# A change to a kernel

A Trainium2 kernel in raw Bass. Each change is traced through the code before it is run; then its result is given, and at the end why.

## The inputs

The reference program's inputs, by name, type and shape:

~~~text
x: float32 [32, 32, 256]
ctx_1024: float32 [32, 257, 256]
mask_1x1xSxS2_fk1: float32 [1, 1, 32, 257]
L0_xattn_Wq: float32 [256, 256]
L0_xattn_bq: float32 [256]
L0_xattn_Wk: float32 [256, 256]
L0_xattn_bk: float32 [256]
L0_xattn_Wv: float32 [256, 256]
L0_xattn_bv: float32 [256]
L0_xattn_Wo: float32 [256, 256]
L0_xattn_bo: float32 [256]
L0_attn_Wqkv: float32 [256, 768]
L0_attn_conv_w: float32 [256, 16, 4]
L0_attn_conv_b: float32 [256]
L0_attn_null_k: float32 [1, 1, 256]
L0_attn_null_v: float32 [1, 1, 256]
L0_attn_W_out: float32 [256, 256]
L0_attn_b_out: float32 [256]
L0_ffn_router_w: float32 [8, 256]
L0_ffn_w1: float32 [8, 1024, 256]
L0_ffn_b1: float32 [8, 1024]
L0_ffn_w2: float32 [8, 256, 1024]
L0_ffn_b2: float32 [8, 256]
L1_xattn_Wq: float32 [256, 256]
L1_xattn_Wk: float32 [256, 256]
L1_xattn_Wv: float32 [256, 256]
L1_xattn_Wo: float32 [256, 256]
L1_xattn_q_norm_w: float32 [16]
L1_xattn_k_norm_w: float32 [16]
L1_ffn_w_gate: float32 [256, 8]
L1_ffn_w1: float32 [8, 256, 512]
L1_ffn_w3: float32 [8, 256, 512]
L1_ffn_w2: float32 [8, 512, 256]
~~~

## The kernel

This version passes the check below. Parts that the changes do not touch are left out, as marked.

~~~python
from contextlib import ExitStack
import concourse.bass as bass
import numpy as np
from concourse import mybir
F32 = mybir.dt.float32
U32 = mybir.dt.uint32
I32 = mybir.dt.int32
ALU = mybir.AluOpType
ACT = mybir.ActivationFunctionType
AX_X = mybir.AxisListType.X
P = 128
B, T, D = 32, 32, 256
S = 257
NH, HD = 16, 16
KC = D // P
NT = B * T // P
QB = P // T
# ... lines 18 to 21 left out
TOK = B * T
E_ = 8
H0, H1 = 1024, 512
TOPK = 2
EB = 4
NTILE = (TOPK * TOK + E_ * (P - 1)) // P
ROUNDS = -(-NTILE // EB)
LAST = NTILE - (ROUNDS - 1) * EB
assert LAST > 1
CF = 4
NKEY = T // CF + 1
# ... lines 33 to 37 left out
C_CS, C_BD, C_KEEP, C_EVEN, C_RQ, C_RK = 178, 1202, 1458, 1586, 1588, 1620
C_IOTA = C_RK + 32 * (KW2 + 1)
C_TRI, C_ONES = C_IOTA + E_, C_IOTA + E_ + P
C_THR = C_ONES + P
C_TILE = C_THR + NT
# ... lines 43 to 49 stand in the diff
NVEC = 14
def shape_constants():
    c = np.zeros((P, NCONST), np.float32)
    p = np.arange(P)
    c[:, C_IDENT:C_IDENT + P] = np.eye(P)
# ... lines 55 to 60 stand in the diff
    d = np.arange(D)
    turn = (np.outer(d, d) % D) * (2 * np.pi / D)
    cs = np.concatenate([np.cos(turn), np.sin(turn)], 1).reshape(KC, P, 2 * D)
    c[:, C_CS:C_CS + KC * 2 * D] = cs.transpose(1, 0, 2).reshape(P, -1)
    turn = (np.outer(p % T, p % T) % T) * (2 * np.pi / T)
    mine = (p[:, None] // T == p[None] // T)
    c[:, C_BD:C_BD + P] = np.cos(turn) * mine
    c[:, C_BD + P:C_BD + 2 * P] = -np.sin(turn) * mine
    q = (p % T)[:, None]
    c[:, C_KEEP:C_KEEP + P] = (p[:, None] // T == p[None] // T) & (p[:, None] <= p[None])
    def rope(pos, theta):
        freqs = np.float32(theta) ** (-np.arange(0, HD, 2, dtype=np.float32) / np.float32(HD))
        ang = pos.astype(np.float32)[:, None] * freqs[None]
        return np.concatenate([np.cos(ang), np.cos(ang), -np.sin(ang), np.sin(ang)], 1) * HD ** 0.5
    c[:, C_RQ:C_RQ + 32] = rope(p % T, 32.0)
# ... lines 76 to 101 left out
def perceiver_block(nc, io, out):
    ctx = ExitStack()
    with ctx:
        def sb(name, shape, dt=F32):
            return ctx.enter_context(nc.sbuf_tensor(name, shape, dt))
# ... lines 107 to 111 left out
        const = sb("const", [P, NCONST])
        vec = sb("vec", [P, NVEC])
        ident = const[:, C_IDENT:C_IDENT + P]
        x = sb("x", [P, NT, D])
        xn = sb("xn", [P, NT, D])
# ... lines 117 to 141 left out
            def take(self, *shape):
                n = int(np.prod(shape))
                v = arena[:, self.at:self.at + n]
                self.at += n
                assert self.at <= 26000, self.at
                if len(shape) == 1:
                    return v
                names = "abcd"[:len(shape)]
                return v.rearrange(f"p ({' '.join(names)}) -> p {' '.join(names)}",
                                   **{m: s for m, s in zip(names, shape)})
# ... lines 152 to 166 left out
        zeroed = sem("zeroed")
        blank = sem("blank")
        gathered = [sem(f"gathered{h}") for h in range(2)]
# ... lines 170 to 179 left out
        xs = [Signals(sem, f"cross{l}_") for l in range(2)]
        selfs = [Signals(sem, f"self{l}_") for l in range(2)]
        ms = Signals(sem, "experts_")
        OF = [len(range(k, NTILE, EB)) for k in range(EB)]
        ar = Arena()
        ctxb = [ar.take(KC, QS) for _ in range(2)]
        dctx = [ar.take(KC, QB, LASTKEY) for _ in range(2)]
        ktb = [ar.take(KC, S) for _ in range(2)]
        vb = [ar.take(KW2, D) for _ in range(2)]
        kraw = [[ar.take(KW2, D) for _ in range(QB)] for _ in range(2)]
        ksq = [ar.take(KW2, D) for _ in range(2)]
        kn = [ar.take(KW2, D) for _ in range(2)]
        krope = [ar.take(KW2, D) for _ in range(2)]
        ka = ar.take(KW2, D)
        kb = ar.take(KW2, D)
        lraw, lsq = ar.take(D), ar.take(D)
        kss = ar.take(QB * KW2, NH)
        kr = ar.take(QB * KW2, NH)
        lss, lr = ar.take(NH), ar.take(NH)
        assert ar.at < 21024
        probT = [ar.take(KW2, 4, P) for _ in range(2)]
        parts_of = ar.take(P)
# ... lines 202 to 209 stand in the diff
        rowsum = [xsmall[:, 8 + 4 * i:12 + 4 * i] for i in range(2)]
        rcp = [xsmall[:, 16 + 4 * i:20 + 4 * i] for i in range(2)]
        rowmax = [xsmall[:, 24 + 4 * i:28 + 4 * i] for i in range(2)]
        root_v = sb("root_v", [P, NT * NH])
        root_t = sb("root_t", [P, NT * NH])
        root_y = sb("root_y", [P, NT * NH], I32)
        qss = root_t
        qr = sb("qr", [P, NT * NH])
        rope_q = ropew[:, 0:32]
        KEYS_AHEAD = (2, 8)
# ... lines 220 to 226 stand in the diff
            pair = (n + c - k2) // 2 if isinstance(n, int) else it + (k + c - k2) // 2
            return n + c, k2, (j + by) % QB, pair
        def there(n):
            return not isinstance(n, int) or 0 <= n < NT
        def batch(n, j):
# ... lines 232 to 237 left out
        ar = Arena()
        kT = ar.take(KC, TOK)
        vT = ar.take(KC, TOK)
# ... lines 241 to 249 left out
        av = [ar.take(NH, HD) for _ in range(2)]
        avT = [ar.take(KC, P) for _ in range(2)]
        aft = [ar.take(2 * D) for _ in range(2)]
        KG = HG * KQ
        ar = Arena()
        xpad = ar.take(NT, NH, PAD)
        xpadT = ar.take(GH, TOK)
        gram = [[ar.take(GH, P) for _ in range(2)] for _ in range(4)]
        gout = [ar.take(GH, P) for _ in range(2)]
        mixed = [ar.take(NH, HD) for _ in range(2)]
        keep = const[:, C_KEEP:C_KEEP + P]
        ar = Arena()
        HC = (H0 // P, H1 // P)
        EW = (KC * H0 + H0 // P * D, 2 * KC * H1 + H1 // P * D)
        ew = [ar.take(max(EW)) for _ in range(EB)]
# ... lines 265 to 275 stand in the diff
        used = [sb(f"used{i}", [P, 2 * E_]) for i in range(4)]
        more_than = sb("more_than", [P, E_, NT])
        slot_base = sb("place", [P, NT, E_])
        picked = sb("picked", [P, NT, E_])
        slotf = sb("slotf", [P, TOPK, NT])
        slot = sb("slot", [P, TOPK, NT], U32)
# ... lines 282 to 289 stand in the diff
        lg = sb("lg", [P, NT, E_])
        pr = sb("pr", [P, NT, E_])
        top = sb("top", [P, NT, 8])
        topi = sb("topi", [P, NT, 8], U32)
        topf = sb("topf", [P, NT, 8])
        gsm = sb("gsm", [P, 4, NT])
# ... lines 296 to 301 left out
        def _(sp):
            sp.dma_start(x[:, :, :], io["x"].rearrange("(t p) d -> p t d", p=P)).then_inc(x_loaded, 16)
            sp.dma_start(const[:, :], io["const"]).then_inc(const_loaded, 16)
            sp.dma_start(vec[:, :], io["vec"]).then_inc(const_loaded, 16)
            def cross_weights(l):
                for dst, src in ((wq[l], "q"), (wkv[l], "kv"), (wo[l], "o")):
                    sp.dma_start(dst[:, :, :], io[f"w{l}{src}"].rearrange("(c p) n -> p c n", p=P)).then_inc(wx_loaded[l], 16)
            cross_weights(0)
            def load_ctx(l, k, n):
                sp.dma_start(ctxb[k], io["ctxT"].rearrange("(c p) n -> p c n", p=P)[:, :, bass.ds(n * QS, QS)])\
                  .then_inc(xs[l][f"ctx{k}"], 16)
            def cross_loads(l):
                load_ctx(l, 0, 0)
                load_ctx(l, 1, 1)
                if l == 0:
                    for c in range(KC):
                        sp.dma_start(ctxl[:, c, :], io["ctxT"].rearrange("(c p) (b s) -> c p b s", p=P, s=S)[c, :, :, LASTKEY],
                                     allow_slow_non_contiguous=True)\
                          .then_inc(lastkeys_loaded, 16)
                    for h in range(QB):
                        sp.dma_start(negmask[T * h:T * h + T, :], io["mask"]).then_inc(mask_loaded, 16)
                    sp.dma_start(bo_bc[:, :], io["bo"]).then_inc(mask_loaded, 16)
                    sp.dma_start(wqkv[:, :, :], io["wqkv"].rearrange("(c p) n -> p c n", p=P)).then_inc(wa_loaded, 16)
                    sp.dma_start(wout[:, :, :], io["wout"].rearrange("(c p) n -> p c n", p=P)).then_inc(wa_loaded, 16)
# ... lines 326 to 331 stand in the diff
                        sp.wait_ge(xs[l]["dc"], (2 * it + k - 1) * QB)
                        load_ctx(l, k, 2 * it + k)
            def expert_traffic(l):
                q = ms
                base = l * NTILE
                def weights(m, k):
                    e = sp.value_load(tile_expert[0:1, bass.ds(m, 1)], min_val=0, max_val=E_ - 1)
                    sp.dma_start(ew[k][:, 0:EW[l]], io[f"ew{l}"][:, bass.ds(e * EW[l], EW[l])]).then_inc(q[f"w{k}"], 16)
                    if l == 0:
# ... lines 341 to 349 stand in the diff
                sp.wait_ge(scattered, 16 * TOPK * NT * (l + 1))
                for k in range(EB):
# ... lines 352 to 369 stand in the diff
            sp.dma_start(rw1[:, :, :], io["rw1"].rearrange("(c p) n -> p c n", p=P)).then_inc(weights_in, 16)
# ... lines 371 to 381 stand in the diff
        def after(eng, sem, value):
            if not isinstance(value, int) or value > 0:
                eng.wait_ge(sem, value)
        def slots(eng, slot, first, last=None):
            for s in range(first, 0 if last is None else last):
                slot(s // QB, s // QB % 2, s % QB, None)
            if last is not None:
                return
            for k in range(2):
                for j in range(QB):
                    slot(k, k, j, None)
            with eng.Fori(1, NT // 2 - 1) as it:
                for k in range(2):
                    for j in range(QB):
                        slot(2 * it + k, k, j, it)
            for k in range(2):
                for j in range(QB):
                    slot(NT - 2 + k, k, j, None)
# ... lines 400 to 407 left out
        def tiles(eng, body):
            for k in range(EB):
                body(k, k, 0, 2)
            with eng.Fori(1, ROUNDS - 1) as it:
                for k in range(EB):
                    body(EB * it + k, k, it, 2)
            for k in range(LAST):
                body(NTILE - LAST + k, k, ROUNDS - 1, min(2, LAST - 1 - k))
        @block.tensor
        def _(pe):
            mm = nc.tensor.matmul
            def turn_xn(s):
                if s == 0:
                    pe.wait_ge(const_loaded, 32)
                for b in range(4):
                    pe.wait_ge(ln_norm, 8 * s + 2 * b + 2)
# ... lines 424 to 430 stand in the diff
                def last_values():
                    pe.wait_ge(lastkeys_loaded, 16 * KC)
                    for m in range(KC):
# ... lines 434 to 441 left out
                def turn_last_keys():
                    pe.wait_ge(q["lastkeys"], 5)
                    for c in range(KC):
                        ins = nc.tensor.transpose(bank[5][:, c * B:c * B + B], lraw[0:B, c * P:c * P + P], ident[0:B, 0:B])
                    ins.then_inc(q["lastkeys"], 1)
                def emptied_before(n, k, j, w, kind):
                    b = batch(n, j)
                    n2, _, j2, _ = ahead(n, k, j, 0, TURN_AHEAD)
                    n3, _, j3, _ = ahead(n, k, j, 0, KEYS_AHEAD[l])
                    if kind == "values" and there(n3):
                        pe.wait_ge(q["kc"], KW2 * batch(n3, j3) + w + 1)
                    elif kind != "turned" and l == 1 and there(n2):
                        pe.wait_ge(q["tc"], KW2 * batch(n2, j2) + w + 1)
# ... lines 455 to 458 left out
                def keys(n, k, j, it, w):
# ... lines 460 to 472 left out
                def turn_keys(n, k, j, it, w):
# ... lines 474 to 477 left out
                    pe.wait_ge(q["krope"], batch(n2, j2) + 1)
# ... lines 479 to 481 left out
                def values(n, k, j, it, w):
# ... lines 483 to 492 left out
                    pe.wait_ge(q["dc"], batch(n2, j2) + 1)
# ... lines 494 to 528 left out
                def weigh(n, k, j, it):
# ... lines 530 to 544 left out
                    for i in range(4):
                        ins = mm(bank[5][32 * i:32 * i + 32, P:2 * P], rcp[j % 2][:, i:i + 1].to_broadcast([P, 32]), ident,
                                 start=True, stop=True)
                    ins.then_inc(q["pvw"], 1)
                def project(n, k, j):
                    if j != OUT_SLOT or (isinstance(n, int) and n == 0):
                        return
                    output(n - 1, k ^ 1)
# ... lines 553 to 559 stand in the diff
                def second_slot(n, k, j, it):
                    scores(n, k, j, it)
                    turn_keys(n, k, j, it, 0)
                    turn_keys(n, k, j, it, 1)
                    turns(n, k, j, it, 0)
                    keys(n, k, j, it, 0)
                    turns(n, k, j, it, 1)
                    if there(n):
                        project(n, k, j)
                    keys(n, k, j, it, 1)
# ... lines 570 to 572 left out
                def slot(n, k, j, it):
# ... lines 574 to 648 left out
            def self_short():
# ... lines 650 to 684 left out
                def weigh(n):
                    pe.wait_ge(q["ptc"], n + 1)
                    pe.wait_ge(q["vbd"], min(n + 2, NT))
                    for a in range(2 * HG):
                        at, end = HG * HD * a, min(HG * HD * (a + 1), D)
# ... lines 690 to 746 left out
            def self_gram():
# ... lines 748 to 778 left out
                def turn_back(n):
                    pe.wait_ge(q["outc"], n + 1)
# ... lines 781 to 794 left out
            def experts(l, s):
                q = ms
                base = l * NTILE
# ... lines 798 to 821 left out
                def turn(m, k, it):
# ... lines 823 to 826 left out
                    ins.then_inc(q["xst"], 1)
                def hidden(m, k, it):
                    pe.wait_ge(q["xsc"], base + m + 1)
                    pe.wait_ge(q[f"w{k}"], (32 if l == 0 else 16) * (2 * l * OF[k] + it + 1))
                    for half in range(2):
# ... lines 832 to 835 left out
                        for i in range(4):
                            for c in range(KC):
                                at = c * H0 + (4 * half + i) * P if l == 0 else half * KC * H1 + c * H1 + i * P
# ... lines 839 to 841 left out
                def lower(m, k):
                    pe.wait_ge(q["upc"], 2 * base + (2 if l == 0 else 1) * (m + 1))
                    after(pe, q["dnc"], base + m - 1)
                    for i in range(nh):
                        at = EW[l] - nh * D + i * D
                        ins = mm(bank[4 + k % 2][:, 0:D], eh[k % 2][:, i, :], ew[k][:, at:at + D], start=(i == 0), stop=(i == nh - 1))
                    ins.then_inc(q["dnw"], 1)
# ... lines 849 to 874 left out
        def _(act):
# ... lines 876 to 885 left out
            def cross(l, early=False):
# ... lines 887 to 896 left out
                def keys(n, k, j, it, w):
# ... lines 898 to 976 left out
                def slot(n, k, j, it):
# ... lines 978 to 996 left out
                elif early:
                    last_values()
                    act.wait_ge(q["lastkeys"], 2)
                    A(lsq[0:B, :], lraw[0:B, :], ACT.Square).then_inc(q["lastkeys"], 1)
                    slots(act, slot, -KEYS_AHEAD[l], 1 - EARLY)
                else:
                    qsq = outT.rearrange("p c n -> p (c n)").rearrange("p (t d) -> p t d", t=NT)
                    for t in range(NT):
                        act.wait_ge(q["qw"], t + 1)
                        A(qsq[:, t, :], bank[4 + t % 2][:, 0:D], ACT.Square)
                        A(xn[:, t, :], bank[4 + t % 2][:, 0:D], copy).then_inc(q["qc"], 1)
# ... lines 1008 to 1022 left out
            def self_short():
# ... lines 1024 to 1028 left out
                def compressed(kind, c):
                    act.wait_ge(q["cvw"], KC * kind + c + 1)
# ... lines 1031 to 1074 left out
            def self_gram():
# ... lines 1076 to 1089 left out
                def weighed(n):
                    act.wait_ge(q["pvw"], n + 1)
                    after(act, q["backw"], n - 1)
                    A(gout[n % 2].rearrange("p r q -> p (r q)"), bank[2][:, :], copy).then_inc(q["outc"], 1)
# ... lines 1094 to 1102 left out
            def experts(l):
                q = ms
                base = l * NTILE
# ... lines 1106 to 1108 left out
                else:
                    act.wait_ge(routed, ROUTED[l]["less_max"])
                    A(gsm[:, 1, :], gsm[:, 0, :], ACT.Exp).then_inc(gate_exp, 1)
                def body(m, k, it, more=True):
# ... lines 1113 to 1121 left out
                    else:
                        after(act, q["upc"], 2 * base + m - 1)
                        act.wait_ge(q["upw"], 2 * base + 2 * m + 1)
# ... lines 1125 to 1137 left out
        def _(dve):
            V = nc.vector
            own = Tally(ln_own)
            def mine(ins):
                dve.wait_ge(ln_own, own.inc(ins))
            def stats(t):
                return V.bn_stats(ln_stats[:, t, :], x[:, t, :])
            def ln(s):
# ... lines 1146 to 1155 left out
                V.tensor_scalar(ln_ve[:, :], ln_mv[:, :, 1], 1e-5, None, ALU.add).then_inc(ln_var, 1)
                dve.wait_ge(ln_std, s + 1)
                mine(V.reciprocal(ln_rs[:, :], ln_sd[:, :]))
                for t in range(NT):
# ... lines 1160 to 1165 stand in the diff
            def cross(l, early=False):
                q = xs[l]
                def maxima(n, k, j, it, half):
                    n2, k2, j2, pair = ahead(n, k, j, it, 1)
                    if not there(n2):
                        return
                    b2 = batch(n2, j2)
# ... lines 1173 to 1177 left out
                    two = slice(2 * half, 2 * half + 2)
                    if l == 0:
# ... lines 1180 to 1185 left out
                        V.tensor_scalar(negmax[p][:, two], rowmax[p][:, two], -1.0, None, ALU.mult).then_inc(q["negmax"], 1)
# ... lines 1187 to 1189 left out
                def shares(n, k, j, it):
                    if not there(n):
                        return
                    b, p = batch(n, j), j % 2
# ... lines 1194 to 1196 left out
                def turned(n, k, j, it):
                    if not there(n):
                        return
                    b = batch(n, j)
                    dve.wait_ge(q["turnw"], KW2 * b + 2)
                    after(dve, q["pvw"], b - 1)
                    V.tensor_copy(probT[j % 2][:, 1, :, :].rearrange("p i q -> p (i q)"), bank[4][:, :]).then_inc(q["turnc"], 1)
                def merge(n, k, j):
# ... lines 1205 to 1224 stand in the diff
                    xv = x.rearrange("p t d -> p (t d)")[:, bass.ds(n * D, D)]
                    ins = V.tensor_tensor(xv, xv, bank[5][:, 0:D], ALU.add)
                    if isinstance(n, int) and n == NT - 1:
                        ins.then_inc(x_ready, 1)
# ... lines 1229 to 1231 left out
                    V.bn_stats(ln_stats.rearrange("p t s -> p (t s)")[:, bass.ds(n * 6, 6)],
                               x.rearrange("p t d -> p (t d)")[:, bass.ds(n * D, D)])
                def sums(n, k, j, it):
                    n2, k2, j2, pair = ahead(n, k, j, it, SUMS_AHEAD)
                    if not there(n2):
                        return
                    b2 = batch(n2, j2)
# ... lines 1239 to 1241 left out
                    V.tensor_reduce(kss[:, KW2 * j2:KW2 * j2 + KW2, :].rearrange("p w h -> p (w h)"),
                                    ksq[j2 % 2].rearrange("p w (h d) -> p (w h) d", d=HD), AX_X, ALU.add).then_inc(q["ss"], 1)
# ... lines 1244 to 1253 left out
                def norm(n, k, j, it):
                    n2, k2, j2, pair = ahead(n, k, j, it, NORM_AHEAD)
                    if not there(n2):
                        return
                    b2 = batch(n2, j2)
                    after(dve, q["krope"], b2 - 1)
                    dve.wait_ge(q["kc"], KW2 * b2 + KW2)
                    V.tensor_tensor(kn[j2 % 2].rearrange("p w (h d) -> p (w h) d", d=HD),
                                    kraw[k2][j2].rearrange("p w (h d) -> p (w h) d", d=HD),
                                    kr[:, KW2 * j2:KW2 * j2 + KW2, :].rearrange("p w h -> p (w h)").unsqueeze(2)
                                    .to_broadcast([P, KW2 * NH, HD]), ALU.mult).then_inc(q["kn"], 1)
# ... lines 1265 to 1275 left out
                def queries(half, step):
# ... lines 1277 to 1283 left out
                    if step == 1:
                        dve.wait_ge(q["qc"], 4 * half + 4)
                        mine(V.tensor_reduce(qss[:, 0:nh], h3(q1), AX_X, ALU.add))
                        inv_root(qr[:, 0:nh], qss[:, 0:nh], nh, mine)
                    elif step == 2:
                        mine(V.tensor_tensor(h3(q0), h3(q0), qr[:, 0:nh].unsqueeze(2).to_broadcast([P, nh, HD]), ALU.mult))
                        dve.wait_ge(q["rw"], 1)
                        mine(V.tensor_tensor(h3(q1), h3(q0), bc(rope_q[:, 0:HD], HD), ALU.mult))
                    else:
                        if half:
                            dve.wait_ge(q["qrope"], 1)
                        V.tensor_tensor(h3(q2)[:, :, 0:8], h3(q0)[:, :, 8:16], bc(rope_q[:, HD:HD + 8], 8), ALU.mult)
                        mine(V.tensor_tensor(h3(q2)[:, :, 8:16], h3(q0)[:, :, 0:8], bc(rope_q[:, HD + 8:2 * HD], 8), ALU.mult))
                        V.tensor_tensor(q0, q1, q2, ALU.add).then_inc(q["qrope"], 1)
                def second_slot(n, k, j, it):
# ... lines 1299 to 1306 stand in the diff
                    shares(n, k, j, it)
                    maxima(n, k, j, it, 1)
                    if j == OUT_SLOT and there(n) and not (isinstance(n, int) and n == 0):
                        added(n - 1)
                    turned(n, k, j, it)
                    sums(n, k, j, it)
                    if isinstance(n, int) and n == 0 and j > 0:
                        queries(1, j)
                def slot(n, k, j, it):
                    if l == 1:
# ... lines 1317 to 1324 stand in the diff
                    maxima(n, k, j, it, 1)
                    shares(n, k, j, it)
                    if j == OUT_SLOT and there(n) and not (isinstance(n, int) and n == 0):
                        added(n - 1)
                    turned(n, k, j, it)
                if l == 0:
                    dve.wait_ge(mask_loaded, 16 * (QB + 1))
                    mine(V.tensor_scalar(negmask[:, :], negmask[:, :], -1e9, None, ALU.mult))
                    for t in range(NT):
# ... lines 1334 to 1340 stand in the diff
                    mine(V.tensor_reduce(lss[0:B, :], lsq[0:B, :].rearrange("p (h d) -> p h d", d=HD), AX_X, ALU.add))
# ... lines 1342 to 1356 stand in the diff
                heads = lambda n: sc[n % 2][:, 0:NH, :]
                def values(n):
                    dve.wait_ge(q["vrw"], n + 1)
                    after(dve, q["pvw"], n - 1)
                    V.tensor_tensor(vbd[n % 2][0:KG, :], bank[0][0:KG, 0:D], const[0:KG, C_HEAD:C_HEAD + D], ALU.mult)\
                     .then_inc(q["vbd"], 1)
                def scores(n):
                    dve.wait_ge(q["sw"], n + 1)
                    after(dve, q["ptw"], n - 1)
                    V.tensor_tensor(heads(n).rearrange("p (c h) k -> p c h k", c=KC),
                                    upper[:, 0:KC, 0:8 * KQ].rearrange("p c (h k) -> p c h k", k=KQ),
                                    const[:, C_OWN:C_OWN + KQ].unsqueeze(1).unsqueeze(1).to_broadcast([P, KC, 8, KQ]), ALU.add)\
# ... lines 1369 to 1373 left out
                def sums(n):
# ... lines 1375 to 1377 left out
                def norm(n):
                    dve.wait_ge(q["pvw"], n + 1)
                    after(dve, q["avw"], n - 1)
                    V.tensor_tensor(av[n % 2], bank[0][:, D:2 * D].rearrange("p (h d) -> p h d", d=HD),
                                    srcp[:, :].unsqueeze(2).to_broadcast([P, NH, HD]), ALU.mult).then_inc(q["normed"], 1)
# ... lines 1383 to 1390 left out
                V.scalar_tensor_tensor(x[:, :, :], bank[7][:, 0:D].unsqueeze(1).to_broadcast([P, NT, D]),
                                       const[:, C_FIRST:C_FIRST + 1], x[:, :, :], ALU.mult, ALU.add).then_inc(q["bias"], 1)
                dve.wait_ge(q["bias"], 1)
                for i in range(4):
                    kind, c = divmod(i, 2)
                    first = (kcT[:, c, :, 0:1] if kind == 0 else
                             vcT[:, c, :, :, :].rearrange("p n r (b k) -> p (n r b) k", k=NKEY)[:, :, 0:1])
                    V.tensor_copy(first, vec[:, (V_NK, V_NV)[kind] + c:(V_NK, V_NV)[kind] + c + 1].unsqueeze(1)
                                  .to_broadcast([P, first.shape[1], 1])).then_inc(q["null"], 1)
# ... lines 1400 to 1412 left out
            def self_gram():
# ... lines 1414 to 1420 left out
                def norm(n):
                    dve.wait_ge(q["backw"], n + 1)
                    o = bank[3][:, :].rearrange("p (h e) -> p h e", e=PAD)
                    mine(V.reciprocal(srcp[:, :], o[:, :, HD]))
                    V.tensor_tensor(mixed[n % 2], o[:, :, 0:HD], srcp[:, :].unsqueeze(2).to_broadcast([P, NH, HD]), ALU.mult)\
                     .then_inc(q["normed"], 1)
                    dve.wait_ge(q["normed"], n + 1)
                    finish(V.tensor_tensor(x[:, n, :], x[:, n, :], mixed[n % 2].rearrange("p h d -> p (h d)"), ALU.add),
                           q["xadd"], n)
                    if n < NT - 1:
                        dve.wait_ge(q["xadd"], n + 1)
                        stats(n)
                turned(1)
                for n in range(NT):
                    for g in (0, 2):
                        dve.wait_ge(q["exp"], 4 * n + g + 1)
                        v = gram[g][n % 2]
                        V.tensor_tensor(v, v, keep.unsqueeze(1).to_broadcast([P, GH, P]), ALU.mult).then_inc(q["keptv"], 1)
# ... lines 1439 to 1443 left out
            def experts(l, s):
                q = ms
                base = l * NTILE
# ... lines 1447 to 1454 left out
                b3 = lambda v: v.unsqueeze(2).to_broadcast([P, NT, E_])
                if l == 0:
                    mine(V.tensor_reduce(gsm[:, 0, :], pr[:, :, :], AX_X, ALU.max))
                    V.tensor_tensor(lg[:, :, :], pr[:, :, :], b3(gsm[:, 0, :]), ALU.subtract).then_inc(routed, 1)
                    dve.wait_ge(gate_exp, l + 1)
                    mine(V.tensor_reduce(gsm[:, 0, :], lg[:, :, :], AX_X, ALU.add))
                    mine(V.reciprocal(gsm[:, 1, :], gsm[:, 0, :]))
                    mine(V.tensor_tensor(pr[:, :, :], lg[:, :, :], b3(gsm[:, 1, :]), ALU.mult))
                for t in range(NT):
                    ins = V.max(top[:, t, :], pr[:, t, :])
                mine(ins)
                for t in range(NT):
# ... lines 1467 to 1472 stand in the diff
                    mine(V.reciprocal(gsm[:, 1, :], gsm[:, 0, :]))
                    V.tensor_tensor(gsm[:, 2, :], top[:, :, 0], gsm[:, 1, :], ALU.mult)
                    mine(V.tensor_tensor(gsm[:, 3, :], top[:, :, 1], gsm[:, 1, :], ALU.mult))
                else:
                    V.tensor_tensor(gsm[:, 0, :], top[:, :, 1], top[:, :, 0], ALU.subtract).then_inc(routed, 1)
                    dve.wait_ge(gate_exp, l + 1)
                    mine(V.tensor_scalar(gsm[:, 0, :], gsm[:, 1, :], 1.0, None, ALU.add))
                    mine(V.reciprocal(gsm[:, 2, :], gsm[:, 0, :]))
                    mine(V.tensor_tensor(gsm[:, 3, :], gsm[:, 1, :], gsm[:, 2, :], ALU.mult))
                iota = const[:, C_IOTA:C_IOTA + E_].unsqueeze(1).to_broadcast([P, NT, E_])
                for i in range(TOPK):
                    ins = V.tensor_tensor(onehot[i][:, :, :], iota, b3(topf[:, :, i]), ALU.is_equal)
                mine(ins)
                flat = lambda v: v.rearrange("p t e -> p (t e)")
                V.tensor_tensor(chosen[:, :], flat(onehot[0]), flat(onehot[1]), ALU.add).then_inc(routed, 1)
                if l == 0:
                    V.tensor_tensor(gate[:, :, :], onehot[0][:, :, :], b3(gsm[:, 2, :]), ALU.mult)
                    mine(V.tensor_tensor(lg[:, :, :], onehot[1][:, :, :], b3(gsm[:, 3, :]), ALU.mult))
                    V.tensor_tensor(gate[:, :, :], gate[:, :, :], lg[:, :, :], ALU.add).then_inc(routed, 1)
# ... lines 1492 to 1509 left out
                V.tensor_copy(slot[:, :, :], slotf[:, :, :]).then_inc(routed, 1)
# ... lines 1511 to 1513 left out
                V.tensor_scalar(tile_expert[:, :], tilef[:, :], float(E_ - 1), None, ALU.min).then_inc(routed, 1)
                if l == 0:
# ... lines 1516 to 1518 left out
                    for t in range(NT):
                        dve.wait_ge(q["cwb"], t + 1)
                        V.tensor_tensor(x[:, t, :], x[:, t, :], bank[4 + t % 2][:, 0:D], ALU.add).then_inc(q["cwbc"], 1)
                def turned(m, k):
                    dve.wait_ge(q["xst"], base + m + 1)
                    V.tensor_copy(exT[k % 2].rearrange("p c q -> p (c q)"), bank[0][:, 0:D]).then_inc(q["xsc"], 1)
                def prod(m, k):
                    if l == 1:
                        dve.wait_ge(q["silu"], m + 1)
                        dve.wait_ge(q["upw"], 2 * base + 2 * m + 2)
                        V.tensor_tensor(eh[k % 2][:, 0:nh, :].rearrange("p c q -> p (c q)"), bank[2][:, :], esilu[k % 2],
                                        ALU.mult).then_inc(q["upc"], 1)
                def outputs(m, k, it):
# ... lines 1532 to 1555 stand in the diff
                    if t < NT - 1 and l == 0:
# ... lines 1557 to 1562 stand in the diff
                (lambda: cross(0), self_short, lambda: experts(0, 2),
                 lambda: cross(1), self_gram, lambda: experts(1, 5))[s]()
        @block.gpsimd
        def _(pool):
            G = nc.gpsimd
            own = Tally(pool_own)
            def cross(l):
                q = xs[l]
                def rope(dst, src, r, first, m, sem_name, base):
                    h4 = lambda v: v.rearrange("p w (h d) -> p w h d", d=HD)
                    table = ropew[0:r, 32 + 32 * first:32 + 32 * (first + m)].rearrange("p (w k) -> p w k", k=2 * HD)
                    bc = lambda a, b: table[:, :, a:b].unsqueeze(2).to_broadcast([r, m, NH, b - a])
                    of, turned, straight = h4(src), h4(kb[0:r, 0:m, :]), h4(ka[0:r, 0:m, :])
                    G.tensor_tensor(turned[:, :, :, 0:8], of[:, :, :, 8:16], bc(HD, HD + 8), ALU.mult).then_inc(q["turned"], 1)
                    G.tensor_tensor(turned[:, :, :, 8:16], of[:, :, :, 0:8], bc(HD + 8, 2 * HD), ALU.mult).then_inc(q["turned"], 1)
                    G.tensor_tensor(straight, of, bc(0, HD), ALU.mult).then_inc(q["turned"], 1)
                    pool.wait_ge(q["turned"], 3 * base + 3)
                    G.tensor_tensor(dst, ka[0:r, 0:m, :], kb[0:r, 0:m, :], ALU.add).then_inc(q[sem_name], 1)
# ... lines 1581 to 1589 left out
                def last_column(n, k, j, it):
# ... lines 1591 to 1595 left out
                    G.tensor_copy(ktb[j2 % 2][:, :, LASTKEY:S], klast[:, :, bass.ds(b2, 1)]).then_inc(q["kl"], 1)
                def differ(n, k, j, it):
# ... lines 1598 to 1604 left out
                    G.tensor_tensor(dctx[k2][:, :, j2, :], of[:, :, 0:LASTKEY],
                                    of[:, :, LASTKEY:S].to_broadcast([P, KC, LASTKEY]), ALU.subtract).then_inc(q["dc"], 1)
                def spread(n, k, c):
                    after(pool, q["scores"], QB * (n - 1))
                    G.tensor_tensor(xq[k][:, c, :, :, :],
# ... lines 1610 to 1612 left out
                                    ALU.mult).then_inc(q["qbd"], 1)
                def slot(n, k, j, it):
# ... lines 1615 to 1626 left out
                else:
# ... lines 1628 to 1637 left out
                    G.memset(mark[:, :], 0.0).then_inc(q["rw"], 1)
# ... lines 1639 to 1652 left out
            def self_short():
# ... lines 1654 to 1658 left out
                G.memset(mark[:, :], 0.0).then_inc(blanked, 1)
                pool.wait_ge(wa_loaded, 48)
                G.tensor_tensor(bdw.rearrange("p a (h o) -> p a h o", o=HD),
                                cw[:, :, :].unsqueeze(2).to_broadcast([P, KC * CF, 8, HD]),
                                const[:, C_HM1:C_HM1 + 8].unsqueeze(1).unsqueeze(3).to_broadcast([P, KC * CF, 8, HD]),
                                ALU.mult).then_inc(q["bdw"], 1)
# ... lines 1665 to 1673 left out
            def self_gram():
# ... lines 1675 to 1677 left out
                own.inc(G.memset(xpad[:, :, :, HD + 1:PAD], 0.0))
                pool.wait_ge(pool_own, own.n)
                G.memset(mark[:, :], 0.0).then_inc(q["pads"], 1)
                for n in range(NT):
                    for g in (1, 3):
                        pool.wait_ge(q["exp"], 4 * n + g + 1)
                        v = gram[g][n % 2]
                        G.tensor_tensor(v, v, keep.unsqueeze(1).to_broadcast([P, GH, P]), ALU.mult).then_inc(q["keptg"], 1)
            def experts(l, s):
                q = ms
                base = l * NTILE
                pool.wait_ge(zeroed, 32)
                pool.wait_ge(routed, ROUTED[l]["slots"])
                pool.wait_ge(ln_norm, NT * (s + 1))
# ... lines 1692 to 1705 stand in the diff
            cross(1)
            self_gram()
            experts(1, 5)
def kernel(**inputs):
    import concourse.bacc as _bacc
    from concourse.bass_utils import run_bass_kernel_spmd as _run
    a = {k: np.asarray(v) for k, v in inputs.items()}
    cols = lambda v: v.reshape(-1, KC, P).transpose(2, 0, 1).reshape(P, -1)
    rows = lambda v: np.broadcast_to(v.reshape(1, -1), (P, v.size))
    chunks = lambda w: w.reshape(E_, -1, P, w.shape[2]).transpose(2, 0, 1, 3).reshape(P, E_, -1)
    expert_rows = lambda *w: np.concatenate([chunks(m) for m in w], 2).reshape(P, -1)
    kv = lambda k, v: np.concatenate([k, v], 1)
    arrays = {
        "x": a["x"].reshape(TOK, D),
# ... lines 1720 to 1745 left out
~~~

## The check

Each version is built for the chip and then run in the instruction-level simulator with its race detector on. The run must end, and the outputs must be finite and agree with the reference within bounds. A version can fail by a data race, a semaphore race, a deadlock, NaN or inf, wrong values, a read of memory that it has not written, or a refusal by the build. The simulator fills memory that was never written with NaN and refuses most reads of bytes that still belong to an earlier tile.

## Change 1, to the kernel above

~~~diff
--- before.py
+++ after.py
@@ -43,7 +43,9 @@
 C_HEAD = C_TILE + NTILE
 C_OWN = C_HEAD + D
 C_FIRST = C_OWN + QB * NKEY
-NCONST = C_FIRST + 1
+C_TOKEN = C_FIRST + 1
+NCONST = C_TOKEN + NT
+ROW = D + 2
 HG = 3
 KQ = QB * NKEY
 V_BQ, V_BK, V_BV, V_CB, V_BO, V_NK, V_NV = 0, 2, 4, 6, 8, 10, 12
@@ -55,6 +57,7 @@
     c[:, C_SAME:C_SAME + 32] = (p[:, None] // T % 2 == np.arange(32)[None] // HD)
     c[:, C_PAIR:C_PAIR + 2] = (p[:, None] // HD % 2 == np.arange(2)[None]) * HD ** -0.5
     c[:, C_EVEN:C_EVEN + 2] = (p[:, None] // HD % 2 == np.arange(2)[None])
+    c[:, C_TOKEN:C_TOKEN + NT] = p[:, None] + P * np.arange(NT)[None] + 1
     same = (p[:, None] // HD == np.arange(8)[None])
     c[:, C_HM1:C_HM1 + 8] = same
     c[:, C_HM16:C_HM16 + 8] = same * D ** -0.5
@@ -202,8 +205,8 @@
         assert ar.at < 21536
         ar.at = 21536
         xq = [ar.take(KC, QB, 2, T) for _ in range(2)]
-        both = ar.take(KC, 2, P)
-        joined, second = ar.take(KC, P), ar.take(KC, P)
+        both = [ar.take(KC, 2, P) for _ in range(2)]
+        joined, second = [v.rearrange("p (c q) -> p c q", c=KC) for v in (lraw, lsq)]
         prob = [ar.take(4, S) for _ in range(2)]
         xsmall = ar.take(64)
         negmax = [xsmall[:, 4 * i:4 * i + 4] for i in range(2)]
@@ -220,7 +223,7 @@
         DIFF_AHEAD = (2, 7)
         SUMS_AHEAD, NORM_AHEAD, ROPE_AHEAD, TURN_AHEAD = 7, 3, 3, 2
         EARLY = 3
-        OUT_SLOT = 2
+        OUT_SLOT = 3
         def ahead(n, k, j, it, by):
             c = (j + by) // QB
             k2 = (k + c) % 2
@@ -265,11 +268,14 @@
         eb1 = [ar.take(H0 // P) for _ in range(EB)]
         eh = [ar.take(H0 // P, P) for _ in range(2)]
         esilu = [ar.take(H1) for _ in range(2)]
-        exs = [ar.take(D) for _ in range(EB)]
+        exs = [ar.take(ROW) for _ in range(EB)]
         exT = [ar.take(KC, P) for _ in range(2)]
         eys = [ar.take(D) for _ in range(2)]
-        eyg = [[ar.take(D) for _ in range(TOPK)] for _ in range(NT)]
-        zero = sb("zero", [P, D])
+        eyg = ar.take(NT, TOPK, D)
+        xrow = eyg.rearrange("p t i d -> p (t i d)")[:, 0:NT * ROW].rearrange("p (t w) -> p t w", w=ROW)
+        zero = sb("zero", [P, ROW])
+        unlike = sb("unlike", [P, 1])
+        dest = [sb(f"dest{k}", [P, 1], U32) for k in range(EB)]
         onehot = [sb(f"onehot{i}", [P, NT, E_]) for i in range(TOPK)]
         chosen = sb("chosen", [P, NT * E_])
         seen = [sb(f"seen{i}", [P, 2 * NT, E_]) for i in range(4)]
@@ -282,8 +288,8 @@
         ends = sb("ends", [P, NTILE, E_])
         tilef = sb("tilef", [P, NTILE])
         tile_expert = sb("tile_expert", [P, NTILE], I32)
-        xslot = [nc.dram_tensor(f"xslot{l}", [NTILE * P, D], F32, kind="Internal").ap() for l in range(2)]
-        yslot = [nc.dram_tensor(f"yslot{l}", [NTILE * P, D], F32, kind="Internal").ap() for l in range(2)]
+        xslot = [nc.dram_tensor(f"xslot{l}", [NTILE * P, ROW], F32, kind="Internal").ap() for l in range(2)]
+        ytok = [nc.dram_tensor(f"ytok{l}", [TOPK * (TOK + 1), D], F32, kind="Internal").ap() for l in range(2)]
         rw0 = sb("rw0", [P, KC, E_])
         rw1 = sb("rw1", [P, KC, E_])
         b2sb = sb("b2sb", [E_, D])
@@ -326,6 +332,8 @@
                     sp.dma_start(cw[:, :, :], io["conv"]).then_inc(wa_loaded, 16)
                     cross_weights(1)
                     sp.dma_start(normw[:, :, :], io["normw"]).then_inc(normw_loaded, 16)
+                if l == 1:
+                    expert_results(0)
                 with sp.Fori(1, NT // 2) as it:
                     for k in range(2):
                         sp.wait_ge(xs[l]["kw"], (2 * it + k - 1) * QB * KW2)
@@ -341,9 +349,6 @@
                         sp.dma_start(eb1[k], io["b1"][:, bass.ds(e * (H0 // P), H0 // P)]).then_inc(q[f"w{k}"], 16)
                 def tokens(m, k):
                     sp.dma_start(exs[k], xslot[l][bass.ds(m * P, P), :]).then_inc(q[f"xs{k}"], 16)
-                def store(m, k):
-                    sp.wait_ge(q["dnc"], base + m + 1)
-                    sp.dma_start(yslot[l][bass.ds(m * P, P), :], eys[k % 2]).then_inc(q[f"ys{k % 2}"], 16)
                 sp.wait_ge(routed, ROUTED[l]["tiles"])
                 weights(0, 0)
                 weights(1, 1)
@@ -352,18 +357,25 @@
                     tokens(k, k)
                 for k in range(2, EB):
                     weights(k, k)
-                def turn_over(m, k, more):
-                    if more:
-                        sp.wait_ge(q["xst"], base + m + 1)
-                        tokens(m + EB, k)
-                        sp.wait_ge(q["dnw"], base + m + 1)
-                        weights(m + EB, k)
-                    store(m, k)
+                def turn_over(m, k):
+                    sp.wait_ge(q["xst"], base + m + 1)
+                    sp.wait_ge(q["dest"], base + m + 1)
+                    tokens(m + EB, k)
+                    sp.wait_ge(q["dnw"], base + m + 1)
+                    weights(m + EB, k)
                 with sp.Fori(0, ROUNDS - 2) as it:
                     for k in range(EB):
-                        turn_over(EB * it + k, k, True)
-                for m in range((ROUNDS - 2) * EB, NTILE):
-                    turn_over(m, m % EB, m + EB < NTILE)
+                        turn_over(EB * it + k, k)
+                for m in range((ROUNDS - 2) * EB, NTILE - EB):
+                    turn_over(m, m % EB)
+            def expert_results(l):
+                for k in range(2):
+                    sp.wait_ge(ms[f"ys{k}"], 16 * (l + 1) * ((NTILE + 1 - k) // 2))
+                for h in range(2):
+                    for i in range(TOPK):
+                        first = i * (TOK + 1) + 1 + h * TOK // 2
+                        sp.dma_start(eyg[:, h * NT // 2:h * NT // 2 + NT // 2, i, :],
+                                     ytok[l][first:first + TOK // 2, :].rearrange("(t p) d -> p t d", p=P)).then_inc(gathered[h], 16)
             cross_loads(0)
             sp.dma_start(rw0[:, :, :], io["rw0"].rearrange("(c p) n -> p c n", p=P)).then_inc(weights_in, 16)
             sp.dma_start(b2sb[:, :], io["b2"]).then_inc(weights_in, 16)
@@ -371,11 +383,12 @@
             sp.wait_ge(blank, 1)
             for l in range(2):
                 sp.dma_start(xslot[l].rearrange("(t p) d -> p t d", p=P),
-                             zero[:, :].unsqueeze(1).to_broadcast([P, NTILE, D])).then_inc(zeroed, 16)
+                             zero[:, :].unsqueeze(1).to_broadcast([P, NTILE, ROW])).then_inc(zeroed, 16)
             expert_traffic(0)
             sp.wait_ge(ms["dnw"], NTILE)
             cross_loads(1)
             expert_traffic(1)
+            expert_results(1)
             sp.wait_ge(x_ready, 6)
             sp.dma_start(out.rearrange("(t p) d -> p t d", p=P), x[:, :, :]).then_inc(out_stored, 16)
             sp.wait_ge(out_stored, 16)
@@ -424,7 +437,7 @@
                     for t in range(2):
                         for c in range(KC):
                             ins = nc.tensor.transpose(bank[b][:, (2 * t + c) * P:(2 * t + c + 1) * P],
-                                                      xn[:, 2 * b + t, c * P:c * P + P], ident)
+                                                      (xrow if s in (2, 5) else xn)[:, 2 * b + t, c * P:c * P + P], ident)
                     ins.then_inc(ln_turned, 1)
             def cross(l, early=False):
                 q = xs[l]
@@ -553,7 +566,7 @@
                 def output(n, k):
                     pe.wait_ge(q["joined"], n + 1)
                     if not isinstance(n, int) or n + 1 < NT:
-                        pe.wait_ge(q["outc"], QB * n + QB + 2)
+                        pe.wait_ge(q["outc"], QB * n + QB + OUT_SLOT)
                     for c in range(KC):
                         ins = mm(bank[5][:, 0:D], joined[:, c, :], wo[l][:, c, :], start=(c == 0), stop=(c == KC - 1))
                     ins.then_inc(q["ow"], 1)
@@ -1160,6 +1173,8 @@
                     to, of = xn[:, t, :], x[:, t, :]
                     if s == 4:
                         to, of = xpad[:, t, :, 0:HD], of.rearrange("p (h d) -> p h d", d=HD)
+                    elif s in (2, 5):
+                        to = xrow[:, t, 0:D]
                     V.tensor_scalar(to, of, ln_mv[:, t, 0:1], ln_rs[:, t:t + 1], ALU.subtract, ALU.mult).then_inc(ln_norm, 1)
             def finish(ins, q, t):
                 ins.then_inc(x_ready if t == NT - 1 else q, 1)
@@ -1205,20 +1220,20 @@
                     b = batch(n, j)
                     dve.wait_ge(q["partc"], b + 1)
                     if j == 0:
-                        after(dve, q["joined"], n)
-                    V.tensor_tensor(both[:, :, :, T * j:T * j + T],
+                        after(dve, q["joined"], n - 1)
+                    V.tensor_tensor(both[k][:, :, :, T * j:T * j + T],
                                     bank[5][:, 0:P].rearrange("p (c e q) -> p c e q", c=KC, e=2),
                                     parts_of.rearrange("p (c e q) -> p c e q", c=KC, e=2), ALU.mult).then_inc(q["outc"], 1)
-                def join(n):
+                def join(n, k):
                     dve.wait_ge(q["outc"], QB * n + QB)
                     after(dve, q["ow"], n)
                     for c in range(KC):
                         V.scalar_tensor_tensor(second[:, c, :].rearrange("p (j q) -> p j q", j=QB),
-                                               both[:, c, 1, :].rearrange("p (j q) -> p j q", j=QB), const[:, C_EVEN + 1:C_EVEN + 2],
+                                               both[k][:, c, 1, :].rearrange("p (j q) -> p j q", j=QB), const[:, C_EVEN + 1:C_EVEN + 2],
                                                vlast[l][:, c, bass.ds(n * QB, QB)].unsqueeze(2).to_broadcast([P, QB, T]),
                                                ALU.mult, ALU.add).then_inc(q["half"], 1)
                     dve.wait_ge(q["half"], KC * n + KC)
-                    V.scalar_tensor_tensor(joined, both[:, :, 0, :], const[:, C_EVEN:C_EVEN + 1], second, ALU.mult, ALU.add)\
+                    V.scalar_tensor_tensor(joined, both[k][:, :, 0, :], const[:, C_EVEN:C_EVEN + 1], second, ALU.mult, ALU.add)\
                      .then_inc(q["joined"], 1)
                 def added(n):
                     dve.wait_ge(q["ow"], n + 1)
@@ -1299,8 +1314,8 @@
                     n0, k0, j0, _ = ahead(n, k, j, it, -1)
                     if not (isinstance(n, int) and n == -1 and j == QB - 2):
                         norm(n, k, j, it)
-                    if j == 1 and there(n) and not (isinstance(n, int) and n == 0):
-                        join(n - 1)
+                    if j == OUT_SLOT - 1 and there(n) and not (isinstance(n, int) and n == 0):
+                        join(n - 1, k ^ 1)
                     if there(n0):
                         merge(n0, k0, j0)
                     maxima(n, k, j, it, 0)
@@ -1317,8 +1332,8 @@
                         second_slot(n, k, j, it)
                         return
                     n0, k0, j0, _ = ahead(n, k, j, it, -1)
-                    if j == 1 and there(n) and not (isinstance(n, int) and n == 0):
-                        join(n - 1)
+                    if j == OUT_SLOT - 1 and there(n) and not (isinstance(n, int) and n == 0):
+                        join(n - 1, k ^ 1)
                     if there(n0):
                         merge(n0, k0, j0)
                     maxima(n, k, j, it, 0)
@@ -1334,7 +1349,7 @@
                         ins = V.tensor_tensor(x[:, t, :], x[:, t, :], bo_bc[:, :], ALU.add)
                     mine(ins)
                     slots(dve, slot, -KEYS_AHEAD[l])
-                elif early:
+                elif early == "last keys":
                     dve.wait_ge(q["lastkeys"], 1)
                     V.tensor_copy(lraw[0:B, :], bank[7][0:B, 0:D]).then_inc(q["lastkeys"], 1)
                     dve.wait_ge(q["lastkeys"], 3)
@@ -1342,15 +1357,21 @@
                     inv_root(lr[0:B, :], lss[0:B, :], NH, mine, B)
                     V.tensor_tensor(lsq[0:B, :].rearrange("p (h d) -> p h d", d=HD), lraw[0:B, :].rearrange("p (h d) -> p h d", d=HD),
                                     lr[0:B, :].unsqueeze(2).to_broadcast([B, NH, HD]), ALU.mult).then_inc(q["lastkeys"], 1)
-                    slots(dve, slot, -KEYS_AHEAD[l], 1 - EARLY)
-                    norm(-1, 1, QB - 2, None)
+                    return
+                elif early:
+                    if early == "two batches' sums":
+                        slots(dve, slot, -KEYS_AHEAD[l], 2 - SUMS_AHEAD)
+                    else:
+                        slots(dve, slot, 2 - SUMS_AHEAD, 3 - SUMS_AHEAD)
                     return
                 else:
+                    slots(dve, slot, 3 - SUMS_AHEAD, 1 - EARLY)
+                    norm(-1, 1, QB - 2, None)
                     for step in range(1, 4):
                         queries(0, step)
                     slots(dve, slot, 1 - EARLY)
                 merge(NT - 1, 1, QB - 1)
-                join(NT - 1)
+                join(NT - 1, 1)
                 added(NT - 1)
             def self_short():
                 q = selfs[0]
@@ -1467,6 +1488,8 @@
                     ins = V.max_index(topi[:, t, :], top[:, t, :], pr[:, t, :])
                 mine(ins)
                 mine(V.tensor_copy(topf[:, :, 0:2], topi[:, :, 0:2]))
+                V.tensor_copy(xrow[:, :, D:D + 1], const[:, C_TOKEN:C_TOKEN + NT].unsqueeze(2))
+                mine(V.tensor_copy(xrow[:, :, D + 1:D + 2], topf[:, :, 0:1]))
                 if l == 0:
                     mine(V.tensor_tensor(gsm[:, 0, :], top[:, :, 0], top[:, :, 1], ALU.add))
                     mine(V.tensor_scalar(gsm[:, 0, :], gsm[:, 0, :], 1e-8, None, ALU.add))
@@ -1532,24 +1555,36 @@
                     after(dve, q[f"ys{k % 2}"], 16 * (l * (OF[k % 2] + OF[k % 2 + 2]) + EB // 2 * it + k // 2))
                     dve.wait_ge(q["dnw"], base + m + 1)
                     V.tensor_copy(eys[k % 2], bank[4 + k % 2][:, 0:D]).then_inc(q["dnc"], 1)
+                def places(m, k):
+                    after(dve, q["dest"], base + m)
+                    V.tensor_tensor(unlike[:, :], exs[k][:, D + 1:D + 2], tilef[:, bass.ds(m, 1)], ALU.not_equal).then_inc(q["unlike"], 1)
+                    dve.wait_ge(q["unlike"], base + m + 1)
+                    V.scalar_tensor_tensor(dest[k][:, :], unlike[:, :], float(TOK + 1), exs[k][:, D:D + 1], ALU.mult, ALU.add)\
+                     .then_inc(q["dest"], 1)
                 def body(m, k, it, more=2):
                     if more > 0:
                         prod(m + 1, (k + 1) % EB)
                     if more > 1:
                         turned(m + 2, (k + 2) % EB)
                     outputs(m, k, it)
+                    if more > 1:
+                        places(m + 2, (k + 2) % EB)
                 turned(0, 0)
+                places(0, 0)
                 prod(0, 0)
                 turned(1, 1)
+                places(1, 1)
                 tiles(dve, body)
                 if l == 0:
-                    cross(1, early=True)
+                    cross(1, early="last keys")
                 for t in range(NT):
-                    dve.wait_ge(gathered[t // (NT // 2)], 16 * TOPK * (NT // 2) * (l + 1))
+                    if l == 0 and t == NT // 2:
+                        cross(1, early="two batches' sums")
+                    dve.wait_ge(gathered[t // (NT // 2)], 16 * TOPK * (l + 1))
                     for i in range(TOPK):
                         if t == 0 and i == 0 and l == 0:
                             dve.wait_ge(q["cwbc"], NT)
-                        ins = V.scalar_tensor_tensor(x[:, t, :], eyg[t][i], gsm[:, 2 + i, t:t + 1], x[:, t, :],
+                        ins = V.scalar_tensor_tensor(x[:, t, :], eyg[:, t, i, :], gsm[:, 2 + i, t:t + 1], x[:, t, :],
                                                      ALU.mult, ALU.add)
                         if t < NT - 1 or i == 0:
                             mine(ins)
@@ -1557,6 +1592,8 @@
                         stats(t)
                 if t == NT - 1:
                     ins.then_inc(x_ready, 1)
+                if l == 0:
+                    cross(1, early="a third batch's sums")
             V.memset(zero[:, :], 0.0).then_inc(blank, 1)
             for s in range(6):
                 ln(s)
@@ -1692,14 +1729,14 @@
                 at = lambda i, t: bass.IndirectOffsetOnAxis(ap=slot[:, i, t:t + 1], axis=0)
                 for t in range(NT):
                     for i in range(TOPK):
-                        G.indirect_dma_start(out=xslot[l], out_offset=at(i, t), in_=xn[:, t, :], in_offset=None)\
+                        G.indirect_dma_start(out=xslot[l], out_offset=at(i, t), in_=xrow[:, t, :], in_offset=None)\
                             .then_inc(scattered, 16)
-                for k in range(2):
-                    pool.wait_ge(q[f"ys{k}"], 16 * (l + 1) * ((NTILE + 1 - k) // 2))
-                for t in range(NT):
-                    for i in range(TOPK):
-                        G.indirect_dma_start(out=eyg[t][i], out_offset=None, in_=yslot[l], in_offset=at(i, t))\
-                            .then_inc(gathered[t // (NT // 2)], 16)
+                for m in range(NTILE):
+                    k = m % EB
+                    pool.wait_ge(q["dest"], base + m + 1)
+                    pool.wait_ge(q["dnc"], base + m + 1)
+                    G.indirect_dma_start(out=ytok[l], out_offset=bass.IndirectOffsetOnAxis(ap=dest[k][:, 0:1], axis=0),
+                                         in_=eys[k % 2], in_offset=None).then_inc(q[f"ys{k % 2}"], 16)
             cross(0)
             self_short()
             experts(0, 2)
~~~

### Trace

1. Hunks in order.
- `C_TOKEN` holds token number + 1; `ROW` = 258.
- `both` is doubled; `joined` and `second` alias `lraw` and `lsq`.
- `OUT_SLOT` goes from 2 to 3.
- `exs`, `zero`, `xslot` become `ROW` wide; `xrow` aliases `eyg`; `unlike` and `dest[k]` are new; `ytok` [2050, 256] replaces `yslot`.
- SP loses `store`, `turn_over` waits on `dest`, and `expert_results` waits on `ys0`/`ys1` and raises `gathered`.
- PE turns `xrow` for s = 2, 5; `output` waits on `outc` (bank 5).
- DVE: `ln` writes `xrow`; `merge` and `join` index `both[k]`; the early cross(1) is split in three; two tag columns are written; `places` is new; the `gathered` count changes.
- Pool scatters `xrow` into `xslot`, then `eys` into `ytok` by `dest[k]`.

2. Constants. NTILE = 3064 // 128 = 23, ROUNDS = 6, LAST = 3, OF = [6, 6, 6, 5], NT = 8, QB = 4.

3. Does the arena hold? The limit is 26000 floats = 104000 bytes.
- Experts: ew 16384 + eb1 32 + eh 2048 + esilu 1024 + exs 1032 + exT 512 + eys 512 = 21544; eyg 4096 gives 25640 floats = 102560 bytes.
- Cross: 21536 + xq 1024 + both 1024 + prob 2056 + xsmall 64 = 25704 floats = 102816 bytes.
Both fit. The passing constant 21536 was the old start of `eyg`; it is now 21544, so `xq[0]` covers the last 8 floats of `eys[1]`. `spread` is partly left out. The `ys` waits precede the `gathered` DMAs, and those precede the update of `x`, from which the queries come.

4. Is `both[k]` overwritten early? `merge(n, 0)` runs in slot (n, 1); the last reader of `both[k]` is `join(n-2)`, which leaves `joined` = n-1. `after(dve, q["joined"], n - 1)` asks exactly that: 1 for n = 2, 6 for n = 7. `join(n - 1, k ^ 1)` and the tail `join(NT - 1, 1)` pick the right half.

5. Bank 5 with `OUT_SLOT` = 3. `output(n-1)` in slot (n, 3) waits for `outc` ≥ 4(n-1)+4+3 = 4n+3. DVE's `merge(n, 2)` at the head of slot (n, 3) raises it to 4n+3: 7 for n = 1, 31 for n = 7. `joined` ≥ n comes from slot (n, 2). The wait of `weigh` on `added` is left out.

6. Aliases `lraw`/`lsq`. `join(0)` follows `outc` ≥ 4, hence weighed scores; the link from `turn_last_keys` through `kl` to the scores is left out. `join` writes `second` and `joined` whole before they are read.

7. `xrow` against `eyg`. `ln` writes columns 0:256, and the two copies write columns 256 and 257 ahead of the `routed` increment for the slots. The Trainium skill, PSUM — Partial Sum Buffer, states that the VectorE queue is strict FIFO, and `mine` waits on the second copy. Pool waits on `routed` and `ln_norm`. SP overwrites these bytes only after `wait_ge(scattered, ...)` and the `ys` waits, so the scatters have finished reading.

8. Counts of `places`. Tiles 0 and 1 come first, then m+2 for m = 0..20: 23 increments of `dest` per layer, matching pool's 23 waits. The largest looped `bass.ds(m, 1)` is 21 < 23. `unlike` is rewritten only after `dest` ≥ base+m. `exs[k]` is read after `turned`'s `xst` wait, and SP's new `dest` wait guards the refill.

9. Is `dest[k]` rewritten under a scatter? `places(m+2)` reuses tile m-2's buffer. `outputs(m)` precedes it and waits `ys{k%2}` ≥ 16(2·it + k//2). For m = 2 that is 16 (tile 0); for m = 9 it is 64 (tiles 1, 3, 5, 7); for m = 20 it is 160 (through tile 18). Tile m-2 has landed each time. The same wait keeps one DMA in flight per `ys` semaphore.

10. Results. `ys0` ends at 16·12 and `ys1` at 16·11, as `(NTILE + 1 - k) // 2` gives. Rows read are 1..512, 513..1024, 1026..1537 and 1538..2049. Each token lands at row token+1 in its first expert's tile and at 1025+token+1 in its second, so every row read is written. `gathered[h]` receives two DMAs per layer, 32(l+1), which equals `16 * TOPK * (l + 1)`.

11. Can the early split hang? DVE now runs slots -8..-5 before `ln(3)`, giving `ss` = 3; slots -4, -3 and `norm` move after it. ACT still runs slots -8..-3 early, and `ln(3)` waits on `ln_std`. If ACT's last early square needs `ss` ≥ 4 a cycle forms; if it needs 3 none does. Those lines are left out. SP's `expert_results(0)` needs only pool's scatters, which need only `dest` and `dnc`, so that part ends.

12. Padding rows. There are 23·128 = 2944 slots for 2048 entries, so 896 rows keep the zero fill: token 0, expert 0. For them `dest` = `unlike`·1025 + 0, which is row 0 in tiles of expert 0 and row 1025 in every other tile. These rows are never read, so values are safe. The Trainium skill, DMA: Bandwidth & Descriptors, requires unique indices in one scatter and says one duplicate lands; each padded tile breaks that.

13. Are two scatters to row 1025 ordered? Scatter m+1 waits on `dest` ≥ m+2 and `dnc` ≥ m+2. `dnc` m+2 comes from `outputs(m+1)`, whose `ys` wait covers tile m-1, the same parity. Tile m raises the other semaphore, and pool never waits on `ys`. For m = 21: scatter 22 needs `dnc` ≥ 23, which follows `ys0` ≥ 176 (tile 20), while tile 21 on `ys1` may be in flight. The same page states that two DMAs from one queue are not ordered in their writes; only the completion semaphore orders them.

14. Do neighbours really share the row? Each expert pads at most 127 rows. All 23 tiles are used only with 896 padding rows over 8 experts; otherwise the trailing tiles are wholly padding. With about 256 entries per expert, about 20 tiles are used, and the last partial tile and the empty ones after it all write row 1025 of `ytok[0]`. The removed `store` wrote disjoint rows `m * P`, and the `xslot` scatters use distinct slots, so this overlap is new: write against write in DRAM with no semaphore between.

15. Weighing. Space, counts, aliases and row coverage close on printed lines. Steps 5 and 11 rest on unseen lines and give no finding; both are met only as possibilities. The unordered writes of adjacent scatters to `ytok` row 1025 follow from printed lines on every schedule and first arise in experts(0), ahead of the split in step 11. The outputs would be unaffected, so only the race detector can catch it. The forecast is a data race in DRAM.

Verdict before the run: it fails with a data race (chance of passing: 40 in 100).

### Result

The version failed with a data race.

~~~text
RaceCondition: Single-core race (core 0)
WRITE(ytok0) without proper synchronization with prior op WRITE(ytok0) that updates experts_ys1 to 160, but this WRITE only waited on experts_ys1 >= 144. Both are SDMA packets (numbered per (queue, engine) ring, over the whole run, in the order their producers registered them): prior is packets on SWDGE queue 0 (qPoolDynamic) engines 0,1,2,3,4,5,6,7,8,9,10,11,12,13,14,15 (#35 on engine 0); current is packets on SWDGE queue 0 (qPoolDynamic) engines 0,1,2,3,4,5,6,7,8,9,10,11,12,13,14,15 (#36 on engine 0): the two DMAs spray these bytes over their engines differently (or the simulator does not kn [cut]
Prior Instruction I-11538 :  PL DMACopy out=[dt.float32@ytok0_set:[[256, 2050], [1, 256]]] in=[dt.float32@arena_set+21288:[[26000, 128], [1, 256]], dt.uint32@dest3_set:[[1, 128], [1, 1]], R[Pool_last_index_11536]] queue=qPoolDynamic mode=Copy oob_is_err=True cce_op=AluOpType.bypass single_packet=False ant_dge_precooked=False  update:S[experts_ys1]+=16
Current Instruction I-11543 :  PL DMACopy out=[dt.float32@ytok0_set:[[256, 2050], [1, 256]]] in=[dt.float32@arena_set+21032:[[26000, 128], [1, 256]], dt.uint32@dest0_set:[[1, 128], [1, 1]], R[Pool_last_index_11541]] queue=qPoolDynamic mode=Copy oob_is_err=True cce_op=AluOpType.bypass single_packet=False ant_dge_precooked=False  update:S[experts_ys0]+=16
~~~

## Trying a fix

Steps 13 and 14 found it. `experts_ys1` 160 with `dest3` is tile 19; `dest0` is tile 20, covered only to 144, tile 17. The cut engine note changes nothing. Pool must wait for the preceding scatter's full count on the other parity's semaphore, which orders every pair.

~~~diff
--- before.py
+++ after.py
@@ -1736,4 +1736,6 @@
                     pool.wait_ge(q["dest"], base + m + 1)
                     pool.wait_ge(q["dnc"], base + m + 1)
+                    p = (m + 1) % 2
+                    after(pool, q[f"ys{p}"], 16 * (l * ((NTILE + 1 - p) // 2) + (m + 1) // 2))
                     G.indirect_dma_start(out=ytok[l], out_offset=bass.IndirectOffsetOnAxis(ap=dest[k][:, 0:1], axis=0),
                                          in_=eys[k % 2], in_offset=None).then_inc(q[f"ys{k % 2}"], 16)
~~~

For tile 20 the new wait asks `ys1` for 160; for tile 22 of the second layer it asks 16·(11 + 11) = 352. Each count comes from scatters already issued, so the wait adds no cycle, and the next increment of that semaphore is issued after it. The duplicate padding rows inside one scatter remain and are never read. The main risk is step 11's possible hang on left-out ACT lines, which the race may have hidden. Chance of passing: 71 in 100.

The patched version passed the check.

The run confirms that ordering each scatter behind its neighbour clears the race, and that step 11's possible hang does not occur in the simulator; the patched version was not run on a chip. It cures the race and gives up the overlap of neighbouring scatters. At m = 0 of the second layer the wait asks 176, which the first layer has already reached. The repeated indices inside one padded scatter could still be mended.

## Why change 1 failed

The rule is in the Trainium skill, DMA: Bandwidth & Descriptors: one queue does not order two DMAs' writes, only the completion semaphore does. Before the change, `store` wrote disjoint rows `m * P`.

`expert_results` reads neither row 0 nor row 1025, so on those rows only the checker objects (not run on a chip). The patched version keeps repeated indices inside one scatter; that page forbids them and says one writer's data lands.

The trace in hindsight. Steps 12 to 14 decided it, and those three steps hold for this failure. Step 15 overstated: it said that space and aliases close on printed lines, although steps 3 and 6 had named left-out lines, and that the shared row follows from printed lines, although it also needs the routing and the left-out lines that fill `tilef`. The failing pair is not step 13's worked example of 21 and 22; it fits step 14's estimate of about 20 used tiles, which was a guess at the routing. The message names no row, so row 1025 is likely rather than shown. Offsets 21032 and 21288 confirm step 3's expert sum. Steps 3, 5, 6 and 11 rested on left-out lines; the patched version differs only in the pool wait, so those doubts close for the simulator. Step 12 said that each padded tile repeats an index; a tile with a single padding row does not.

To carry over. When stores to disjoint rows become indirect scatters, compute the index that padding entries receive. If two scatters can share a row, check that the later one is issued only once the earlier one is known complete, as by a wait, its own or one that it follows, for the earlier one's full completion count; a wait that guards only the later one's source buffer need not cover it.
